# A change to a kernel

A Trainium2 kernel in Tile for eight cores. Each change is traced through the code before it is run; then its result is given, and at the end why.

## The inputs

From the reference program:

~~~python
kernel_name = 'mk_audio_tower_d1_tok_audfeat512_r4_b3d935'
~~~

The reference program's inputs, by name, type and shape, before any split over the cores:

~~~text
x: bfloat16 [64, 125, 64]
L0_tok_W: bfloat16 [128, 320]
L0_tok_b: bfloat16 [128]
L0_tok_gamma: bfloat16 [128]
L0_tok_beta: bfloat16 [128]
L0_attn_Wq: bfloat16 [128, 128]
L0_attn_bq: bfloat16 [128]
L0_attn_Wk: bfloat16 [128, 128]
L0_attn_bk: bfloat16 [128]
L0_attn_Wv: bfloat16 [128, 128]
L0_attn_bv: bfloat16 [128]
L0_attn_Wo: bfloat16 [128, 128]
L0_attn_bo: bfloat16 [128]
L0_ffn_Wr: bfloat16 [128, 4]
L0_ffn_br: bfloat16 [4]
L0_ffn_Wgate: bfloat16 [4, 128, 4]
L0_ffn_bgate: bfloat16 [4, 4]
L0_ffn_W1: bfloat16 [16, 128, 512]
L0_ffn_W3: bfloat16 [16, 128, 512]
L0_ffn_W2: bfloat16 [16, 512, 128]
~~~

## The kernel

This version passes the check below. Parts that the changes do not touch are left out, as marked.

~~~python
import numpy as np
import concourse.bass as bass
from concourse import mybir
F32 = mybir.dt.float32
F16 = mybir.dt.float16
BF = mybir.dt.bfloat16
A = mybir.ActivationFunctionType
O = mybir.AluOpType
X = mybir.AxisListType.X
PSUM = bass.MemoryType.PSUM
NB, T, D, H, E, HID = 8, 121, 128, 8, 16, 512
NT = NB * T
CORES = ("core_a", "core_b", "hbm")
def input_shard_spec():
    return {"x": (CORES, None, None)}
def const_tables():
    c32 = np.zeros((128, 4 * T), np.float32)
    theta = (1.0 / 10000.0 ** (np.arange(0, 16, 2, dtype=np.float32) / 16)).astype(np.float32)
    ang = np.arange(T, dtype=np.float32)[:, None] * theta[None, :]
    ang = np.concatenate([ang, ang], axis=1)
    c32[:, 0:T] = np.tile(np.cos(ang).T, (8, 1))
    c32[:, T:2 * T] = np.tile(np.sin(ang).T, (8, 1))
    c16 = np.zeros((128, 128 + 512), np.float16)
    c16[:, 0:128] = np.eye(128)
    for g in range(4):
        for k in range(4):
            c16[32 * g + k, 128 + 128 * k:128 + 128 * (k + 1)] = 1.0
    c16b = np.zeros((128, 128 + 128 + 48 + 48 * 32), np.float16)
    c16b[:, 0:128] = np.arange(128)[:, None] < np.arange(128)[None, :]
    c16b[:, 128:256] = np.arange(128)[None, :]
    c16b[:, 256:304] = np.arange(48)[None, :]
    tok = np.arange(8)[None, :, None, None] * 128 + np.arange(128)[:, None, None, None]
    c16b[:, 304:] = np.broadcast_to(tok, (128, 8, 4, 48)).reshape(128, -1)
    c16c = np.zeros((128, 1024), np.float16)
    c16c[:] = np.arange(1024)[None, :]
    r32 = np.zeros((128, 16 + 16 + 128), np.float32)
    r32[:, 0:16] = np.arange(16) * 128
    r32[:, 16:32] = 15 * 128 - np.arange(16) * 128
    r32[:, 32:160] = np.tile(np.arange(16) * 128 + 1, 8)
    return c32, c16, c16b, c16c, r32
def kernel(tc, ins, outs):
    nc = tc.nc
    W = {k[3:]: v for k, v in ins.items() if k != "x"}
    c32n, c16n, c16bn, c16cn, r32n = const_tables()
    c16bd = nc.inline_tensor(c16bn, name="tab_f16b")
    c16cd = nc.inline_tensor(c16cn, name="tab_f16c")
    r32d = nc.inline_tensor(r32n, name="tab_r32")
    c32d = nc.inline_tensor(c32n, name="tab_f32")
    c16d = nc.inline_tensor(c16n, name="tab_f16")
    with tc.tile_pool(name="sb", bufs=1) as sb, tc.tile_pool(name="wk", bufs=2) as wk, \
            tc.tile_pool(name="dr", bufs=1, space=bass.MemoryType.DRAM) as dr, \
            tc.tile_pool(name="ps", bufs=1, space=PSUM) as ps:
        def pmm(shape, dt=F32):
            return ps.tile(shape, dt, name="mm", tag="mm", bufs=2)
        def ptr(shape, dt=F32):
            return ps.tile(shape, dt, name="tr", tag="tr", bufs=1)
        def dram(h, off, ap):
# ... lines 58 to 99 stand in the diff
        nc.vector.tensor_copy(out=idb[:], in_=id16)
        id32 = sb.tile([128, 128], F32, name="id32")
        nc.vector.tensor_copy(out=id32[:], in_=id16)
        ones = sb.tile([1, 512], BF, name="ones")
        nc.vector.memset(ones[:], 1.0)
        nc.scalar.preload_act_table_set("natural_log_exp_and_others")
        wT = sb.tile([128, 3, 128], BF, name="wT")
        for c in range(3):
            pt = ptr([128, 128], BF)
            c0 = (0, 128, 192)[c]
            nc.tensor.transpose(pt[:], wt[:, c0:c0 + 128], idb[:])
            nc.scalar.copy(wT[:, c, :], pt[:])
        xT = sb.tile([128, NB, 124], BF, name="xT")
        for hf in range(2):
            pt = pmm([128, 4, 124], BF)
            for j in range(4):
                nc.tensor.transpose(pt[:, j, :], xw[:, hf * 4 + j, :], idb[:124, :124])
            nc.vector.tensor_copy(out=xT[:, hf * 4:hf * 4 + 4, :], in_=pt[:])
        stat = sb.tile([128, 12], F32, name="stat")
        for hf in range(2):
            py = pmm([128, 4, T])
# ... lines 121 to 137 stand in the diff
            for j in range(4):
                b = hf * 4 + j
                nc.tensor.matmul(py[:T, j, :], xT[:, b, 0:T], wT[:, 0, :], start=True, stop=False)
                nc.tensor.matmul(py[:T, j, :], xT[:, b, 2:T + 2], wT[:, 1, :], start=False, stop=False)
                nc.tensor.matmul(py[:T, j, :], xT[64:128, b, 3:T + 3], wT[64:128, 2, :], start=False, stop=False)
                nc.tensor.matmul(py[:T, j, :], ones[0:1, 0:T], rows[0:1, 0, :], start=False, stop=True)
            nc.scalar.activation(h[:T, hf * 4:hf * 4 + 4, :], py[:T], A.Relu)
        w16 = sb.tile([128, 2, 128], F16, name="w16")
        nc.gpsimd.tensor_copy(out=w16[:, 0, :], in_=wqkv[:, 0, :])
        wqv = wqkv[:, 0, :].rearrange("p (h s d) -> p h s d", h=8, s=2)
        wrv = w16[:, 1, :].rearrange("p (h s d) -> p h s d", h=8, s=2)
        nc.gpsimd.tensor_scalar(out=wrv[:, :, 0, :], in0=wqv[:, :, 1, :], scalar1=-1.0, scalar2=None, op0=O.mult)
        nc.gpsimd.tensor_copy(out=wrv[:, :, 1, :], in_=wqv[:, :, 0, :])
        brow = sb.tile([1, 3, 128], F16, name="brow")
        bqv = rows[0:1, 1, :].rearrange("p (h s d) -> p h s d", h=8, s=2)
        brv = brow[0:1, 0, :].rearrange("p (h s d) -> p h s d", h=8, s=2)
        nc.gpsimd.tensor_scalar(out=brv[:, :, 0, :], in0=bqv[:, :, 1, :], scalar1=-1.0, scalar2=None, op0=O.mult)
        nc.gpsimd.tensor_copy(out=brv[:, :, 1, :], in_=bqv[:, :, 0, :])
        wve = sb.tile([128, 2, 128], F16, name="wve")
        bve = sb.tile([1, 2, 128], F16, name="bve")
        nc.gpsimd.memset(wve[:], 0.0)
        nc.gpsimd.memset(bve[:], 0.0)
        wvv = wqkv[:, 1, :].rearrange("p (g s d) -> p g s d", g=4, s=2)
        bvv = rows[0:1, 2, :].rearrange("p (g s d) -> p g s d", g=4, s=2)
        for s in range(2):
            nc.gpsimd.tensor_copy(out=wve[:, s, :].rearrange("p (g s d) -> p g s d", g=4, s=2)[:, :, s, :],
                                  in_=wvv[:, :, s, :])
            nc.gpsimd.tensor_copy(out=bve[:, s, :].rearrange("p (g s d) -> p g s d", g=4, s=2)[:, :, s, :],
                                  in_=bvv[:, :, s, :])
        wv17 = sb.tile([128, H, 17], F16, name="wv17")
        bv17 = sb.tile([1, H, 17], F16, name="bv17")
        nc.gpsimd.memset(wv17[:], 0.0)
        nc.gpsimd.memset(bv17[:], 1.0)
        nc.gpsimd.tensor_copy(out=wv17[:, :, 0:16], in_=wqkv[:, 1, :].rearrange("p (h d) -> p h d", h=8))
        nc.gpsimd.tensor_copy(out=bv17[:, :, 0:16], in_=rows[0:1, 2, :].rearrange("p (h d) -> p h d", h=8))
        wo16 = sb.tile([128, 128], F16, name="wo16")
# ... lines 174 to 179 stand in the diff
            nc.scalar.activation(out, var, A.Ln, bias=eps[:out.shape[0], 0:1])
            nc.scalar.activation(out, out, A.Exp, scale=-0.5)
        mv = sb.tile([128, 2], F32, name="mv")
        nc.vector.bn_aggr(out=mv[:], in_=gst[:].rearrange("p a b -> p (a b)"))
        ss = sb.tile([128, 4], F32, name="ss")
        rsqrt(ss[:, 0:1], mv[:, 1:2])
        nc.vector.tensor_tensor(out=ss[:, 1:2], in0=ss[:, 0:1], in1=gb32[:, 0:1], op=O.mult)
        nc.vector.tensor_tensor(out=ss[:, 2:3], in0=mv[:, 0:1], in1=ss[:, 1:2], op=O.mult)
        nc.vector.tensor_tensor(out=ss[:, 3:4], in0=gb32[:, 1:2], in1=ss[:, 2:3], op=O.subtract)
        pb = ptr([128, 2, 128])
        nc.tensor.matmul(pb[:, 0, :], ss[:, 1:2].to_broadcast([128, 128]), id32[:], start=True, stop=True)
        nc.tensor.matmul(pb[:, 1, :], ss[:, 3:4].to_broadcast([128, 128]), id32[:], start=True, stop=True)
        sbb = sb.tile([128, 2, 128], F32, name="sbb")
        nc.scalar.copy(sbb[:], pb[:])
        hx = sb.tile([128, NB, D], F32, name="hx")
        st1 = sb.tile([128, NB, 6], F32, name="st1")
# ... lines 196 to 303 stand in the diff
            nc.vector.tensor_tensor(out=on[:T].rearrange("p a h d -> p (a h) d"),
# ... lines 305 to 310 stand in the diff
            oT = wk.tile([128, 2, 128], F16, name="oT")
            nc.scalar.copy(oT[:, :, 0:T], pt[:, :, 0:T])
            pw = pmm([128, 2, D])
            for j in range(2):
                nc.tensor.matmul(pw[:T, j, :], oT[:, j, 0:T], wo16[:], start=True, stop=False)
                nc.tensor.matmul(pw[:T, j, :], ones[0:1, 0:T], rows[0:1, 3, :], start=False, stop=True)
            bs = slice(bp * 2, bp * 2 + 2)
            nc.vector.tensor_tensor(out=h1[:T, bs, :], in0=pw[:T], in1=hx[:T, bs, :], op=O.add)
            for b in range(bp * 2, bp * 2 + 2):
                nc.vector.bn_stats(out=st2[:T, b, :], in_=h1[:T, b, :])
                nc.vector.bn_aggr(out=ma2[:T, b, :], in_=st2[:T, b, :])
# ... lines 322 to 341 stand in the diff
        ex = sb.tile([128, NG, 4], F32, name="ex")
        e2 = sb.tile([128, NG, 4], F32, name="e2")
        msk = sb.tile([128, NG, 4], F32, name="msk")
        def col(i):
            return m1[:T, :, i:i + 1]
        def bc(i):
            return m1[:T, :, i:i + 1].to_broadcast([T, NG, 4])
        V = nc.vector
        V.tensor_reduce(out=col(0), in_=l4, axis=X, op=O.max)
        V.tensor_tensor(out=ex[:T], in0=l4, in1=bc(0), op=O.subtract)
        nc.scalar.activation(ex[:T], ex[:T], A.Exp)
        tie = sb.tile([128, 4], mybir.dt.uint32, name="tie")
        for i in range(4):
            nc.gpsimd.memset(tie[:, i:i + 1], 3 - i)
        exi = ex[:T].bitcast(mybir.dt.uint32)
        V.tensor_single_scalar(out=exi, in_=exi, scalar=0xFFFFFFFC, op=O.bitwise_and)
        V.tensor_tensor(out=exi, in0=exi, in1=tie[:T].unsqueeze(1).to_broadcast([T, NG, 4]), op=O.bitwise_or)
        V.tensor_reduce(out=col(1), in_=ex[:T], axis=X, op=O.add)
        V.tensor_reduce(out=col(2), in_=ex[:T], axis=X, op=O.max)
        V.tensor_tensor(out=msk[:T], in0=ex[:T], in1=bc(2), op=O.is_lt)
        V.tensor_tensor(out=e2[:T], in0=ex[:T], in1=msk[:T], op=O.mult)
        V.tensor_reduce(out=col(3), in_=e2[:T], axis=X, op=O.max)
        V.tensor_tensor(out=col(4), in0=col(2), in1=col(3), op=O.add)
        V.tensor_scalar(out=col(5), in0=col(1), scalar1=0.9, scalar2=None, op0=O.mult)
        V.tensor_tensor(out=col(7), in0=col(4), in1=col(5), op=O.is_gt)
        V.tensor_tensor(out=col(5), in0=col(4), in1=col(5), op=O.is_le)
        V.tensor_tensor(out=col(3), in0=col(3), in1=col(5), op=O.mult)
        V.tensor_tensor(out=col(4), in0=col(2), in1=col(3), op=O.add)
        V.scalar_tensor_tensor(out=col(4), in0=col(1), scalar=1e-9, in1=col(4), op0=O.mult, op1=O.add)
        V.reciprocal(col(6), col(4))
        V.tensor_tensor(out=col(7), in0=col(7), in1=col(2), op=O.mult)
        V.tensor_tensor(out=col(7), in0=col(7), in1=col(3), op=O.add)
        V.tensor_tensor(out=msk[:T], in0=ex[:T], in1=bc(7), op=O.is_ge)
        V.tensor_tensor(out=e2[:T], in0=ex[:T], in1=msk[:T], op=O.mult)
        V.tensor_tensor(out=e2[:T], in0=e2[:T], in1=bc(6), op=O.mult)
        tw = sb.tile([128, NB, 4, 4], F32, name="tw")
        e2v = e2[:T].rearrange("p (b g) e -> p b g e", g=5)
        gw = sb.tile([128, NB, 4], F32, name="gw")
        V.tensor_scalar(out=gw[:T], in0=e2v[:, :, 0, :], scalar1=0.5, scalar2=None, op0=O.mult)
        for b in range(NB):
            V.tensor_tensor(out=tw[:T, b], in0=e2v[:, b, 1:5, :],
                            in1=gw[:T, b].unsqueeze(2).to_broadcast([T, 4, 4]), op=O.mult)
        KT, KS = 48, 24
        I32 = mybir.dt.int32
        tri = c16b[:T, 0:128]
        i128 = c16b[:T, 128:256]
        i48 = c16b[:T, 256:304]
        tokt = c16b[:T, 304:304 + 1536].rearrange("p (a k) -> p a k", k=48)
        ones16 = sb.tile([128, 128], F16, name="ones16")
        nc.gpsimd.memset(ones16[:], 1.0)
        twf = tw[:T].rearrange("p b g e -> p b (g e)")
        mk = sb.tile([128, NB, E], F16, name="mk")
        V.tensor_single_scalar(out=mk[:T], in_=twf, scalar=0.0, op=O.is_gt)
        prk = pmm([128, NB + 1, E])
# ... lines 396 to 398 left out
        for b in range(NB - 1):
            nc.tensor.matmul(prk[:, b + 1:NB, :], ones16[:T],
                             mk[:T, b:b + 1, :].to_broadcast([T, NB - 1 - b, E]), start=False, stop=(b == NB - 2))
        cni = sb.tile([128, E], I32, name="cni")
        ov = sb.tile([128, 3, E], F32, name="ov")
        V.tensor_scalar(out=cni[:], in0=prk[:, NB, :], scalar1=127.0, scalar2=128.0, op0=O.add, op1=O.max)
        V.tensor_single_scalar(out=cni[:], in_=cni[:], scalar=7, op=O.arith_shift_right)
        V.tensor_scalar(out=ov[:, 0, :], in0=cni[:], scalar1=-1.0, scalar2=128.0, op0=O.add, op1=O.mult)
        V.tensor_tensor_scan(out=ov[:, 1, :], data0=ones16[:, 0:E], data1=ov[:, 0, :], initial=0.0, op0=O.mult, op1=O.add)
        V.tensor_tensor(out=ov[:, 2, :], in0=ov[:, 1, :], in1=ov[:, 0, :], op=O.subtract)
        V.tensor_tensor(out=ov[:, 2, :], in0=ov[:, 2, :], in1=r32[:, 16:32], op=O.add)
        eof = sb.tile([1, 32, E], F32, name="eof")
        eo = sb.tile([1, 33], F32, name="eo")
        eoi = sb.tile([1, 33], I32, name="eoi")
        ovb = sb.tile([1, E], F32, name="ovb")
        V.tensor_scalar(out=ovb[:], in0=ov[0:1, 1, :], scalar1=1.0 / 128, scalar2=None, op0=O.mult)
        V.tensor_tensor(out=eof[:], in0=ovb[:].unsqueeze(1).to_broadcast([1, 32, E]),
                        in1=c16b[0:1, 256:288].unsqueeze(2).to_broadcast([1, 32, E]), op=O.is_le)
        V.tensor_reduce(out=eo[0:1, 0:32], in_=eof[:], axis=X, op=O.add)
        V.tensor_copy(out=eo[0:1, 32:33], in_=ovb[0:1, E - 1:E])
        V.tensor_scalar(out=eoi[0:1, 0:32], in0=eo[0:1, 0:32], scalar1=float(E - 1), scalar2=None, op0=O.min)
        V.tensor_copy(out=eoi[0:1, 32:33], in_=eo[0:1, 32:33])
        key = sb.tile([128, NB, E], F32, name="key")
        kg = sb.tile([128, NB, E], F32, name="kg")
        V.tensor_scalar(out=kg[:T], in0=prk[:T, 0:NB, :], scalar1=128.0, scalar2=None, op0=O.is_ge)
        V.tensor_tensor(out=kg[:T], in0=kg[:T], in1=ov[:T, 2, :].unsqueeze(1).to_broadcast([T, NB, E]), op=O.mult)
        V.tensor_tensor(out=key[:T], in0=prk[:T, 0:NB, :], in1=r32[:T, 32:160].rearrange("p (b e) -> p b e", b=NB), op=O.add)
        V.tensor_tensor(out=key[:T], in0=key[:T], in1=kg[:T], op=O.add)
        V.tensor_tensor(out=key[:T], in0=key[:T], in1=mk[:T], op=O.mult)
        kx = sb.tile([128, NB, 8], F32, name="kx")
        for b in range(NB):
            V.max(out=kx[:T, b, :], in_=key[:T, b, :])
        kw = sb.tile([128, NB, 4, E], F32, name="kw")
        for j in range(4):
            V.tensor_tensor(out=kw[:T, :, j, :], in0=key[:T], in1=kx[:T, :, j:j + 1].to_broadcast([T, NB, E]), op=O.is_equal)
            V.tensor_tensor(out=kw[:T, :, j, :], in0=kw[:T, :, j, :], in1=twf, op=O.mult)
        wp = sb.tile([128, NB, 4], F32, name="wp")
        V.tensor_reduce(out=wp[:T], in_=kw[:T], axis=X, op=O.add)
        wph = sb.tile([128, NB, 4], F16, name="wph")
        V.tensor_scalar(out=wph[:T], in0=wp[:T], scalar1=1024.0, scalar2=None, op0=O.mult)
        kd = sb.tile([128, NB, 4], I32, name="kd")
        ki = sb.tile([128, NB, 4], I32, name="ki")
        ks = sb.tile([128, NB * 4], F32, name="ks")
        kt = sb.tile([128, NB * 4], F16, name="kt")
        V.tensor_scalar(out=kd[:T], in0=kx[:T, :, 0:4], scalar1=-1.0, scalar2=None, op0=O.add)
        V.tensor_single_scalar(out=ki[:T], in_=kd[:T], scalar=127, op=O.bitwise_and)
        V.tensor_copy(out=ks[:T], in_=ki[:T].rearrange("p b j -> p (b j)"))
        V.tensor_single_scalar(out=ki[:T], in_=kd[:T], scalar=7, op=O.arith_shift_right)
        V.tensor_copy(out=kt[:T], in_=ki[:T].rearrange("p b j -> p (b j)"))
        ohs = sb.tile([128, NB * 4, 128], F16, name="ohs")
        for i in range(NB * 4):
            V.tensor_scalar(out=ohs[:T, i, :], in0=i128, scalar1=ks[:T, i:i + 1], scalar2=None, op0=O.is_equal)
        oht = sb.tile([128, NB * 4, 2, KT], F16, name="oht")
        oeq = sb.tile([128, NB * 4, KT], F16, name="oeq")
        V.tensor_tensor(out=oeq[:T], in0=kt[:T].unsqueeze(2).to_broadcast([T, NB * 4, KT]),
                        in1=i48.unsqueeze(1).to_broadcast([T, NB * 4, KT]), op=O.is_equal)
        V.tensor_tensor(out=oht[:T, :, 0, :], in0=oeq[:T], in1=tokt, op=O.mult)
        V.tensor_tensor(out=oht[:T, :, 1, :], in0=oeq[:T],
                        in1=wph[:T].rearrange("p b j -> p (b j)").unsqueeze(2).to_broadcast([T, NB * 4, KT]), op=O.mult)
        psl = pmm([128, 2, KT])
        for i in range(NB * 4):
            nc.tensor.matmul(psl[:], ohs[:T, i, :], oht[:T, i], start=(i == 0), stop=(i == NB * 4 - 1))
        sidx = sb.tile([128, KT], mybir.dt.uint32, name="sidx")
        stok = sb.tile([128, KT], F32, name="stok")
        swt = sb.tile([128, KT], F32, name="swt")
        V.tensor_copy(out=sidx[:], in_=psl[:, 0, :])
        V.tensor_copy(out=stok[:], in_=psl[:, 0, :])
        V.tensor_scalar(out=swt[:], in0=psl[:, 1, :], scalar1=1.0 / 1024, scalar2=None, op0=O.mult)
# ... lines 467 to 473 stand in the diff
            if k < E:
                w1k, w3k, w2k = w1[:, k, :], w3[:, k, :], w2[:, k]
            else:
                er = nc.values_load(eoi[0:1, k - E:k - E + 1], engines=[mybir.EngineType.SP], min_val=0, max_val=E - 1)
                wd = wk.tile([128, 3, HID], BF, name="wd", bufs=3)
                nc.sync.dma_start(out=wd[:, 0, :], in_=W["ffn_W1"][bass.ds(er, 1)].rearrange("e d h -> d (e h)"))
# ... lines 480 to 489 stand in the diff
                nc.tensor.matmul(pa[:, c, :], w1k[:, c:HID:4], xgT[:], start=True, stop=True)
            for c in range(4):
                nc.tensor.matmul(pb2[:, c, :], w3k[:, c:HID:4], xgT[:], start=True, stop=True)
            sa = wk.tile([128, 4, 128], BF, name="sa", bufs=3)
            nc.scalar.activation(sa[:], pa[:], A.Silu)
            hT = wk.tile([128, 4, 128], BF, name="hT", bufs=3)
            V.tensor_tensor(out=hT[:], in0=pb2[:], in1=sa[:], op=O.mult)
# ... lines 497 to 515 stand in the diff
        for hf in range(2):
            V.tensor_tensor(out=h1[:T, hf * 4:hf * 4 + 4, :], in0=acc[hf][:T], in1=h1[:T, hf * 4:hf * 4 + 4, :], op=O.add)
        mine = sb.tile([128, NB * D], BF, name="mine")
        nc.vector.memset(mine[96:128], 0.0)
        nc.vector.tensor_copy(out=mine[:T].rearrange("p (b d) -> p b d", b=NB), in_=h1[:T])
        every = sb.tile([128, 8, NB * D], BF, name="every")
        with tc.collective(replica_groups=[list(range(8))], shared_outs=[every[:]], sems=1) as cc:
            (recv,) = cc.sems
            inc = cc.remote_dma_broadcast_einops(every[:], mine[:], remote_sem=recv, repeat="R p f -> S p R f")
            cc.wait_inc(recv, inc, acquire=[every[:]])
        for r in range(8):
            (nc.sync if r % 2 else nc.scalar).dma_start(
                out=outs[0][r * NB:(r + 1) * NB].rearrange("b t d -> t b d"),
                in_=every[:T, r, :].rearrange("p (b d) -> p b d", b=NB))
~~~

## The check

Each version is built for the chip and then run in the instruction-level simulator with its race detector on. The run must end, and the outputs must be finite and agree with the reference within bounds. A version can fail by a data race, a semaphore race, a deadlock, NaN or inf, wrong values, a read of memory that it has not written, or a refusal by the build. The simulator fills memory that was never written with NaN and refuses most reads of bytes that still belong to an earlier tile. Tile gives a tile its slot at its first write; tiles of one tag take their slots in the order in which the code first writes them, while other ready work may be reordered; a deadlock over slots is found when the kernel is built.

## Change 1, to the kernel above

~~~diff
--- before.py
+++ after.py
@@ -58,42 +58,31 @@
             return bass.AP(h[:].tensor if not hasattr(h, "name") else h, off, ap)
         xw = sb.tile([124, NB, 128], BF, name="xw")
         xs = ins["x"][:, :, :]
+        wt = sb.tile([128, 320], BF, name="wt")
+        c16 = sb.tile([128, 640], F16, name="c16")
+        c32 = sb.tile([128, 4 * T], F32, name="c32")
+        tb = sb.tile([128, 1], BF, name="tb")
+        gb = sb.tile([128, 2], BF, name="gb")
+        rows = sb.tile([1, 6, 128], BF, name="rows")
+        wqkv = sb.tile([128, 3, 128], BF, name="wqkv")
+        wrt = sb.tile([128, 20], BF, name="wrt")
+        c16b = sb.tile([128, 128 + 128 + 48 + 48 * 32], F16, name="c16b")
+        c16c = sb.tile([128, 1024], F16, name="c16c")
+        r32 = sb.tile([128, 160], F32, name="r32")
         nc.sync.dma_start(out=xw[:], in_=bass.AP(xs.tensor, xs.offset, [[64, 124], [125 * 64, NB], [1, 128]]))
-        wt = sb.tile([128, 320], BF, name="wt")
         nc.scalar.dma_start(out=wt[:], in_=W["tok_W"][:, :])
-        c16 = sb.tile([128, 640], F16, name="c16")
         nc.scalar.dma_start(out=c16[:], in_=c16d[:, :])
-        c32 = sb.tile([128, 4 * T], F32, name="c32")
+        nc.sync.dma_start(out=tb[:], in_=W["tok_b"][:].unsqueeze(1))
+        nc.gpsimd.dma_start(out=rows[0:1, 0, :], in_=W["tok_b"][:].unsqueeze(0))
+        for i, k in enumerate(["attn_Wq", "attn_Wv", "attn_Wo"]):
+            nc.sync.dma_start(out=wqkv[:, i, :], in_=W[k][:, :])
+        for i, k in enumerate(["attn_bq", "attn_bv", "attn_bo"]):
+            nc.gpsimd.dma_start(out=rows[0:1, 1 + i, :], in_=W[k][:].unsqueeze(0))
+        nc.sync.dma_start(out=gb[:, 0:1], in_=W["tok_gamma"][:].unsqueeze(1))
+        nc.sync.dma_start(out=gb[:, 1:2], in_=W["tok_beta"][:].unsqueeze(1))
         nc.sync.dma_start(out=c32[:], in_=c32d[:, :])
-        rows = sb.tile([1, 6, 128], BF, name="rows")
-        for i, k in enumerate(["tok_b", "attn_bq", "attn_bv", "attn_bo"]):
-            nc.sync.dma_start(out=rows[0:1, i, :], in_=W[k][:].unsqueeze(0))
-        nc.sync.dma_start(out=rows[0:1, 4, 0:4], in_=W["ffn_br"][:].unsqueeze(0))
-        nc.sync.dma_start(out=rows[0:1, 4, 4:20], in_=W["ffn_bgate"][:, :].flatten().unsqueeze(0))
-        gb = sb.tile([128, 2], BF, name="gb")
-        nc.scalar.dma_start(out=gb[:, 0:1], in_=W["tok_gamma"][:].unsqueeze(1))
-        nc.scalar.dma_start(out=gb[:, 1:2], in_=W["tok_beta"][:].unsqueeze(1))
-        wqkv = sb.tile([128, 3, 128], BF, name="wqkv")
-        for i, k in enumerate(["attn_Wq", "attn_Wv", "attn_Wo"]):
-            nc.scalar.dma_start(out=wqkv[:, i, :], in_=W[k][:, :])
-        wrt = sb.tile([128, 20], BF, name="wrt")
-        nc.sync.dma_start(out=wrt[:, 0:4], in_=W["ffn_Wr"][:, :])
-        nc.sync.dma_start(out=wrt[:, 4:20].rearrange("p (g e) -> p g e", g=4),
-                          in_=W["ffn_Wgate"][:, :, :].rearrange("g d e -> d g e"))
-        w1 = sb.tile([128, E, HID], BF, name="w1")
-        w3 = sb.tile([128, E, HID], BF, name="w3")
-        w2 = sb.tile([128, E, 4, D], BF, name="w2")
-        for e0 in range(0, E, 4):
-            nc.sync.dma_start(out=w1[:, e0:e0 + 4, :], in_=W["ffn_W1"][e0:e0 + 4].rearrange("e d h -> d e h"))
-            nc.sync.dma_start(out=w3[:, e0:e0 + 4, :], in_=W["ffn_W3"][e0:e0 + 4].rearrange("e d h -> d e h"))
-            nc.sync.dma_start(out=w2[:, e0:e0 + 4, :, :],
-                              in_=W["ffn_W2"][e0:e0 + 4].rearrange("e (p c) d -> p e c d", c=4))
-        c16b = sb.tile([128, 128 + 128 + 48 + 48 * 32], F16, name="c16b")
-        nc.sync.dma_start(out=c16b[:], in_=c16bd[:, :])
-        c16c = sb.tile([128, 1024], F16, name="c16c")
-        nc.sync.dma_start(out=c16c[:], in_=c16cd[:, :])
-        r32 = sb.tile([128, 160], F32, name="r32")
-        nc.sync.dma_start(out=r32[:], in_=r32d[:, :])
+        nc.gpsimd.dma_start(out=rows[0:1, 4, 0:4], in_=W["ffn_br"][:].unsqueeze(0))
+        nc.gpsimd.dma_start(out=rows[0:1, 4, 4:20], in_=W["ffn_bgate"][:, :].flatten().unsqueeze(0))
         x2d = dr.tile([NB * 128, D], F16, name="x2d")
         id16 = c16[:, 0:128]
         idb = sb.tile([128, 128], BF, name="idb")
@@ -121,17 +110,36 @@
             bs = slice(hf * 4, hf * 4 + 4)
             nc.tensor.matmul(py[:], wT[:, 0, :], xT[:, bs, 0:T], start=True, stop=False)
             nc.tensor.matmul(py[:], wT[:, 1, :], xT[:, bs, 2:T + 2], start=False, stop=False)
-            nc.tensor.matmul(py[:], wT[64:128, 2, :], xT[64:128, bs, 3:T + 3], start=False, stop=False)
-            nc.tensor.matmul(py[:].rearrange("p a b -> p (a b)"), rows[0:1, 0, :], ones[0:1, 0:4 * T],
-                             start=False, stop=True)
+            nc.tensor.matmul(py[:], wT[64:128, 2, :], xT[64:128, bs, 3:T + 3], start=False, stop=True)
             yr = wk.tile([128, 4 * T], F32, name="yr")
-            nc.scalar.activation(yr[:], py[:].rearrange("p a b -> p (a b)"), A.Relu)
+            nc.scalar.activation(yr[:], py[:].rearrange("p a b -> p (a b)"), A.Relu, bias=tb[:, 0:1])
             nc.vector.bn_stats(out=stat[:, hf * 6:hf * 6 + 6], in_=yr[:])
         gst = sb.tile([128, 8, 12], F32, name="gst")
         with tc.collective(replica_groups=[list(range(8))], shared_outs=[gst[:]], sems=1) as cc:
             (recv,) = cc.sems
             inc = cc.remote_dma_broadcast_einops(gst[:], stat[:], remote_sem=recv, repeat="R p f -> S p R f")
             cc.wait_inc(recv, inc, acquire=[gst[:]])
+        w1 = sb.tile([128, E, HID], BF, name="w1")
+        w3 = sb.tile([128, E, HID], BF, name="w3")
+        w2 = sb.tile([128, E, 4, D], BF, name="w2")
+        nc.gpsimd.tensor_copy(out=c16b[:, 0:1], in_=gst[:, 0, 0:1])
+        nc.gpsimd.tensor_copy(out=c16c[:, 0:1], in_=gst[:, 0, 0:1])
+        nc.gpsimd.tensor_copy(out=r32[:, 0:1], in_=gst[:, 0, 0:1])
+        nc.gpsimd.tensor_copy(out=wrt[:, 0:20:19], in_=gst[:, 0, 0:2])
+        for w in (w1, w3):
+            nc.gpsimd.tensor_copy(out=w[:, 0:E:4, 0], in_=gst[:, 0, 0:4])
+        nc.gpsimd.tensor_copy(out=w2[:, 0:E:4, 0, 0], in_=gst[:, 0, 0:4])
+        nc.sync.dma_start(out=wrt[:, 0:4], in_=W["ffn_Wr"][:, :])
+        nc.sync.dma_start(out=wrt[:, 4:20].rearrange("p (g e) -> p g e", g=4),
+                          in_=W["ffn_Wgate"][:, :, :].rearrange("g d e -> d g e"))
+        nc.sync.dma_start(out=c16b[:], in_=c16bd[:, :])
+        nc.sync.dma_start(out=c16c[:], in_=c16cd[:, :])
+        nc.sync.dma_start(out=r32[:], in_=r32d[:, :])
+        for e0 in range(0, E, 4):
+            nc.sync.dma_start(out=w1[:, e0:e0 + 4, :], in_=W["ffn_W1"][e0:e0 + 4].rearrange("e d h -> d e h"))
+            nc.sync.dma_start(out=w3[:, e0:e0 + 4, :], in_=W["ffn_W3"][e0:e0 + 4].rearrange("e d h -> d e h"))
+            nc.sync.dma_start(out=w2[:, e0:e0 + 4, :, :],
+                              in_=W["ffn_W2"][e0:e0 + 4].rearrange("e (p c) d -> p e c d", c=4))
         h = sb.tile([128, NB, D], F32, name="h")
         for hf in range(2):
             py = pmm([128, 4, D])
@@ -174,6 +182,11 @@
         nc.gpsimd.tensor_copy(out=wo16[:], in_=wqkv[:, 2, :])
         gb32 = sb.tile([128, 2], F32, name="gb32")
         nc.gpsimd.tensor_copy(out=gb32[:], in_=gb[:])
+        pc = ptr([128, 4])
+        for i, r in enumerate([rows[0:1, 1, :], brow[0:1, 0, :], bve[0:1, 0, :], bve[0:1, 1, :]]):
+            nc.tensor.matmul(pc[:, i:i + 1], r, ones[0:1, 0:1], start=True, stop=True)
+        bcol = sb.tile([128, 4], F32, name="bcol")
+        nc.scalar.copy(bcol[:], pc[:])
         eps = sb.tile([128, 1], F32, name="eps")
         nc.vector.memset(eps[:], 1e-5)
         def rsqrt(out, var):
@@ -196,108 +209,115 @@
         ma1 = sb.tile([128, NB, 2], F32, name="ma1")
         r1 = sb.tile([128, NB, 4], F32, name="r1")
         xn = sb.tile([128, NB, D], F16, name="xn")
-        xnT = sb.tile([128, NT + 8], F16, name="xnT")
-        nc.gpsimd.memset(xnT[:, NT:NT + 8], 0.0)
-        for hf in range(2):
-            bs = slice(hf * 4, hf * 4 + 4)
-            nc.vector.tensor_tensor(out=h[:T, bs, :], in0=h[:T, bs, :],
-                                    in1=sbb[:T, 0, :].unsqueeze(1).to_broadcast([T, 4, D]), op=O.mult)
-            nc.vector.tensor_tensor(out=h[:T, bs, :], in0=h[:T, bs, :],
-                                    in1=sbb[:T, 1, :].unsqueeze(1).to_broadcast([T, 4, D]), op=O.add)
-            for b in range(hf * 4, hf * 4 + 4):
-                nc.vector.bn_stats(out=st1[:T, b, :], in_=h[:T, b, :])
-                nc.vector.bn_aggr(out=ma1[:T, b, :], in_=st1[:T, b, :])
-            rsqrt(r1[:T, bs, 0:1], ma1[:T, bs, 1:2])
-            nc.vector.tensor_scalar(out=r1[:T, bs, 1:2], in0=r1[:T, bs, 0:1], scalar1=1.0, scalar2=None, op0=O.add)
-            nc.vector.scalar_tensor_tensor(out=r1[:T, bs, 2:3], in0=ma1[:T, bs, 0:1], scalar=-1.0,
-                                           in1=r1[:T, bs, 0:1], op0=O.mult, op1=O.mult)
-            pt = pmm([128, 4, T + 1], F16)
-            for j in range(4):
-                b = hf * 4 + j
-                nc.vector.tensor_scalar(out=xn[:T, b, :], in0=h[:T, b, :], scalar1=r1[:T, b, 0:1],
-                                        scalar2=r1[:T, b, 2:3], op0=O.mult, op1=O.add)
-                nc.gpsimd.tensor_scalar(out=hx[:T, b, :], in0=h[:T, b, :], scalar1=r1[:T, b, 1:2],
-                                        scalar2=r1[:T, b, 2:3], op0=O.mult, op1=O.add)
-                nc.tensor.transpose(pt[:, j, 0:T], xn[:T, b, :], id16[:T, :T])
-            nc.scalar.copy(xnT[:, hf * 4 * T:(hf + 1) * 4 * T].rearrange("p (a b) -> p a b", a=4), pt[:, :, 0:T])
-        qT = sb.tile([128, NT], F16, name="qT")
-        vT = sb.tile([128, 2, NT + 8], F16, name="vT")
-        nc.gpsimd.memset(vT[:, :, NT:NT + 8], 0.0)
+        xnT = sb.tile([128, NB, 128], F16, name="xnT")
+        nc.gpsimd.memset(xnT[:, :, T:128], 0.0)
+        qT = sb.tile([128, NB, 128], F16, name="qT")
+        nc.gpsimd.memset(qT[:, :, T:128], 0.0)
+        vT = sb.tile([128, 2, NB, 128], F16, name="vT")
+        nc.gpsimd.memset(vT[:, :, :, T:128], 0.0)
         vt = sb.tile([128, NB, H * 17], F16, name="vt")
-        for hf in range(2):
-            ts = slice(hf * 4 * T, (hf + 1) * 4 * T)
-            pr = []
-            for r in range(2):
-                pq = pmm([128, 4, T])
-                f = pq[:].rearrange("p a b -> p (a b)")
-                nc.tensor.matmul(f, w16[:, r, :], xnT[:, ts], start=True, stop=False)
-                nc.tensor.matmul(f, rows[0:1, 1, :] if r == 0 else brow[0:1, 0, :], ones[0:1, 0:4 * T],
-                                 start=False, stop=True)
-                qq = wk.tile([128, 4, T], F32, name="qq", bufs=4)
-                nc.vector.tensor_tensor(out=qq[:], in0=pq[:],
-                                        in1=c32[:, r * T:(r + 1) * T].unsqueeze(1).to_broadcast([128, 4, T]), op=O.mult)
-                pr.append(qq)
-            nc.gpsimd.tensor_tensor(out=qT[:, ts], in0=pr[0][:].rearrange("p a b -> p (a b)"),
-                                    in1=pr[1][:].rearrange("p a b -> p (a b)"), op=O.add)
-            for s in range(2):
-                pv = pmm([128, 4 * T])
-                nc.tensor.matmul(pv[:], wve[:, s, :], xnT[:, ts], start=True, stop=False)
-                nc.tensor.matmul(pv[:], bve[0:1, s, :], ones[0:1, 0:4 * T], start=False, stop=True)
-                nc.scalar.copy(vT[:, s, ts], pv[:])
-            for j in range(4):
-                b = hf * 4 + j
-                pv = pmm([128, H * 17])
-                nc.tensor.matmul(pv[:], xnT[:, b * T:b * T + 128], wv17[:].rearrange("p a b -> p (a b)"),
-                                 start=True, stop=False)
-                nc.tensor.matmul(pv[:], ones[0:1, 0:128], bv17[:].rearrange("p a b -> p (a b)"), start=False, stop=True)
-                nc.scalar.copy(vt[:T, b, :], pv[:T])
         h1 = sb.tile([128, NB, D], F32, name="h1")
         st2 = sb.tile([128, NB, 6], F32, name="st2")
         ma2 = sb.tile([128, NB, 2], F32, name="ma2")
         r2 = sb.tile([128, NB, 2], F32, name="r2")
         x2 = sb.tile([128, NB, D], F16, name="x2")
-        x2T = sb.tile([128, NT + 8], F16, name="x2T")
-        nc.gpsimd.memset(x2T[:, NT:NT + 8], 0.0)
         lg = sb.tile([128, NB, 20], F32, name="lg")
-        for bp in range(NB // 2):
-            ets = []
+        mxs = [sb.tile([128, 4, 32], F16, name="mx%d" % i) for i in range(2)]
+        for m in mxs:
+            nc.gpsimd.memset(m[:], 0.0)
+        eTs = [[sb.tile([128, 4 * T + 8], F16, name="eT%d_%d" % (i, g)) for g in range(4)] for i in range(2)]
+        for i in range(2):
+            for g in range(4):
+                nc.gpsimd.memset(eTs[i][g][:, 4 * T:4 * T + 8], 0.0)
+        def pre_ln(hf, eng):
+            bs = slice(hf * 4, hf * 4 + 4)
+            eng.tensor_tensor(out=h[:T, bs, :], in0=h[:T, bs, :],
+                              in1=sbb[:T, 0, :].unsqueeze(1).to_broadcast([T, 4, D]), op=O.mult)
+            eng.tensor_tensor(out=h[:T, bs, :], in0=h[:T, bs, :],
+                              in1=sbb[:T, 1, :].unsqueeze(1).to_broadcast([T, 4, D]), op=O.add)
+            for b in range(hf * 4, hf * 4 + 4):
+                nc.vector.bn_stats(out=st1[:T, b, :], in_=h[:T, b, :])
+                nc.vector.bn_aggr(out=ma1[:T, b, :], in_=st1[:T, b, :])
+            rsqrt(r1[:T, bs, 0:1], ma1[:T, bs, 1:2])
+            nc.vector.scalar_tensor_tensor(out=r1[:T, bs, 2:3], in0=ma1[:T, bs, 0:1], scalar=-1.0,
+                                           in1=r1[:T, bs, 0:1], op0=O.mult, op1=O.mult)
+            nc.gpsimd.tensor_scalar(out=r1[:T, bs, 1:2], in0=r1[:T, bs, 0:1], scalar1=1.0, scalar2=None, op0=O.add)
+            pt = pmm([128, 4, T + 1], F16)
+            for j in range(4):
+                b = hf * 4 + j
+                if j % 2 == 0:
+                    nc.vector.tensor_scalar(out=xn[:T, b, :], in0=h[:T, b, :], scalar1=r1[:T, b, 0:1],
+                                            scalar2=r1[:T, b, 2:3], op0=O.mult, op1=O.add)
+                else:
+                    nc.scalar.activation(xn[:T, b, :], h[:T, b, :], A.Identity, bias=r1[:T, b, 2:3], scale=r1[:T, b, 0:1])
+                nc.tensor.transpose(pt[:, j, 0:T], xn[:T, b, :], id16[:T, :T])
+            nc.scalar.copy(xnT[:, bs, 0:T], pt[:, :, 0:T])
+            for j in range(4):
+                b = hf * 4 + j
+                nc.gpsimd.tensor_scalar(out=hx[:T, b, :], in0=h[:T, b, :], scalar1=r1[:T, b, 1:2],
+                                        scalar2=r1[:T, b, 2:3], op0=O.mult, op1=O.add)
+        def pre_qv(hf):
+            bs = slice(hf * 4, hf * 4 + 4)
+            pr = []
+            for r in range(2):
+                pq = pmm([128, 4, T])
+                nc.tensor.matmul(pq[:], w16[:, r, :], xnT[:, bs, 0:T], start=True, stop=True)
+                qq = wk.tile([128, 4, T], F32, name="qq", bufs=4)
+                nc.vector.scalar_tensor_tensor(out=qq[:], in0=pq[:], scalar=bcol[:, r:r + 1],
+                                               in1=c32[:, r * T:(r + 1) * T].unsqueeze(1).to_broadcast([128, 4, T]),
+                                               op0=O.add, op1=O.mult)
+                pr.append(qq)
+            nc.vector.tensor_tensor(out=qT[:, bs, 0:T], in0=pr[0][:], in1=pr[1][:], op=O.add)
+            for s in range(2):
+                pv = pmm([128, 4, T])
+                nc.tensor.matmul(pv[:], wve[:, s, :], xnT[:, bs, 0:T], start=True, stop=True)
+                nc.scalar.activation(vT[:, s, bs, 0:T], pv[:], A.Identity, bias=bcol[:, 2 + s:3 + s])
+        def pre_vt(hf):
+            for j in range(4):
+                b = hf * 4 + j
+                pv = pmm([128, H * 17])
+                nc.tensor.matmul(pv[:], xnT[:, b, :], wv17[:].rearrange("p a b -> p (a b)"),
+                                 start=True, stop=False)
+                nc.tensor.matmul(pv[:], ones[0:1, 0:128], bv17[:].rearrange("p a b -> p (a b)"), start=False, stop=True)
+                nc.scalar.copy(vt[:T, b, :], pv[:T])
+        def att_a(bp):
             for g in range(4):
                 rs = slice(32 * g, 32 * g + 32)
                 s1 = ps.tile([128, 4, T], F32, name="s1", tag="s1", bufs=2)
                 for j in range(2):
                     b = bp * 2 + j
                     for s in range(2):
-                        nc.tensor.matmul(s1[:T, j * 2 + s, :], qT[rs, b * T:(b + 1) * T], vT[rs, s, b * T:(b + 1) * T],
+                        nc.tensor.matmul(s1[:, j * 2 + s, :], qT[rs, b, :], vT[rs, s, b, 0:T],
                                          start=True, stop=True)
-                mx = wk.tile([128, 4], F16, name="mx", bufs=3)
-                nc.vector.tensor_reduce(out=mx[:T, :], in_=s1[:T], axis=X, op=O.max)
-                pm = ptr([128, T], F16)
-                nc.tensor.transpose(pm[32 * g:32 * g + 4, :], mx[:T, :], id16[:T, :T])
-                mT = wk.tile([128, T], F16, name="mT", bufs=3)
-                nc.vector.tensor_scalar(out=mT[32 * g:32 * g + 4, :], in0=pm[32 * g:32 * g + 4, :], scalar1=-1.0,
-                                        scalar2=None, op0=O.mult)
+                nc.vector.tensor_reduce(out=mxs[bp % 2][:T, g, 0:4], in_=s1[:T], axis=X, op=O.max)
+        def att_b(bp):
+            pm = ptr([128, T], F16)
+            nc.tensor.transpose(pm[:], mxs[bp % 2][:T].rearrange("p g k -> p (g k)"), id16[:T, :T])
+            mT = wk.tile([128, T], F16, name="mT", bufs=2)
+            nc.scalar.activation(mT[:], pm[:], A.Copy, scale=-1.0)
+            for g in range(4):
+                rs = slice(32 * g, 32 * g + 32)
                 sT = ps.tile([128, 4, T], F32, name="sT", tag="sT", bufs=2)
                 for j in range(2):
                     b = bp * 2 + j
                     for s in range(2):
                         k = j * 2 + s
-                        nc.tensor.matmul(sT[:, k, :], vT[rs, s, b * T:b * T + 128], qT[rs, b * T:(b + 1) * T],
+                        nc.tensor.matmul(sT[:, k, :], vT[rs, s, b, :], qT[rs, b, 0:T],
                                          start=True, stop=False)
                         nc.tensor.matmul(sT[:, k, :], c16[32 * g:32 * g + 4, 128 + 128 * k:256 + 128 * k],
                                          mT[32 * g:32 * g + 4, :], start=False, stop=True)
-                eT = wk.tile([128, 4 * T + 8], F16, name="eT", bufs=6)
-                nc.gpsimd.memset(eT[:, 4 * T:4 * T + 8], 0.0)
-                nc.scalar.activation(eT[:T, 0:4 * T], sT[:T].rearrange("p a b -> p (a b)"), A.Exp, scale=0.25)
-                ets.append(eT)
+                nc.scalar.activation(eTs[bp % 2][g][:T, 0:4 * T], sT[:T].rearrange("p a b -> p (a b)"), A.Exp, scale=0.25)
+        ons = {}
+        def att_c1(bp):
             po = ps.tile([128, 2, H, 17], F32, name="po", tag="po", bufs=1)
-            for j in range(2):
-                b = bp * 2 + j
-                for g in range(4):
+            for g in range(4):
+                for j in range(2):
+                    b = bp * 2 + j
                     for s in range(2):
                         k = j * 2 + s
                         hd = 2 * g + s
-                        nc.tensor.matmul(po[:, j, hd, :], ets[g][:T, k * T:k * T + 128], vt[:T, b, hd * 17:hd * 17 + 17],
-                                         start=True, stop=True)
+                        nc.tensor.matmul(po[:, j, hd, :], eTs[bp % 2][g][:T, k * T:k * T + 128],
+                                         vt[:T, b, hd * 17:hd * 17 + 17], start=True, stop=True)
             rc = wk.tile([128, 2, H], F32, name="rc")
             nc.vector.reciprocal(rc[:T], po[:T, :, :, 16])
             on = wk.tile([128, 2, H, 16], F16, name="on")
@@ -305,6 +325,9 @@
                                     in0=po[:T].rearrange("p a h d -> p (a h) d")[:, :, 0:16],
                                     in1=rc[:T].rearrange("p a h -> p (a h)").unsqueeze(2).to_broadcast([T, 16, 16]),
                                     op=O.mult)
+            ons[bp] = on
+        def att_c2(bp):
+            on = ons[bp]
             pt = pmm([128, 2, 128], F16)
             for j in range(2):
                 nc.tensor.transpose(pt[:, j, 0:T], on[:T, j].rearrange("p h d -> p (h d)"), id16[:T, :T])
@@ -322,20 +345,53 @@
             rsqrt(r2[:T, bs, 0:1], ma2[:T, bs, 1:2])
             nc.vector.scalar_tensor_tensor(out=r2[:T, bs, 1:2], in0=ma2[:T, bs, 0:1], scalar=-1.0,
                                            in1=r2[:T, bs, 0:1], op0=O.mult, op1=O.mult)
+            for j in range(2):
+                b = bp * 2 + j
+                if j:
+                    nc.scalar.activation(x2[:T, b, :], h1[:T, b, :], A.Identity, bias=r2[:T, b, 1:2], scale=r2[:T, b, 0:1])
+                else:
+                    nc.vector.tensor_scalar(out=x2[:T, b, :], in0=h1[:T, b, :], scalar1=r2[:T, b, 0:1],
+                                            scalar2=r2[:T, b, 1:2], op0=O.mult, op1=O.add)
+            nc.sync.dma_start(out=x2d[bp * 256:bp * 256 + 256, :].rearrange("(b t) d -> t b d", b=2)[:T],
+                              in_=x2[:T, bs, :])
+        def att_c3(bp):
+            bs = slice(bp * 2, bp * 2 + 2)
             pt = pmm([128, 2, T + 1], F16)
             for j in range(2):
-                b = bp * 2 + j
-                nc.scalar.activation(x2[:T, b, :], h1[:T, b, :], A.Identity, bias=r2[:T, b, 1:2], scale=r2[:T, b, 0:1])
-                nc.tensor.transpose(pt[:, j, 0:T], x2[:T, b, :], id16[:T, :T])
-            nc.vector.tensor_copy(out=x2T[:, bp * 2 * T:(bp + 1) * 2 * T].rearrange("p (a b) -> p a b", a=2), in_=pt[:, :, 0:T])
-            nc.sync.dma_start(out=x2d[bp * 256:bp * 256 + 256, :].rearrange("(b t) d -> t b d", b=2)[:T],
-                              in_=x2[:T, bs, :])
+                nc.tensor.transpose(pt[:, j, 0:T], x2[:T, bp * 2 + j, :], id16[:T, :T])
+            x2T = wk.tile([128, 2, T + 1], F16, name="x2T")
+            nc.scalar.copy(x2T[:, :, 0:T], pt[:, :, 0:T])
             pl = ptr([128, 2, 20])
             for j in range(2):
-                b = bp * 2 + j
-                nc.tensor.matmul(pl[:T, j, :], x2T[:, b * T:b * T + T], wrt[:], start=True, stop=False)
+                nc.tensor.matmul(pl[:T, j, :], x2T[:, j, 0:T], wrt[:], start=True, stop=False)
                 nc.tensor.matmul(pl[:T, j, :], ones[0:1, 0:T], rows[0:1, 4, 0:20], start=False, stop=True)
             nc.vector.tensor_copy(out=lg[:T, bs, :], in_=pl[:T])
+        pre_ln(0, nc.vector)
+        pre_qv(0)
+        att_a(0)
+        pre_ln(1, nc.gpsimd)
+        att_a(1)
+        att_b(0)
+        pre_vt(0)
+        pre_qv(1)
+        att_b(1)
+        att_c1(0)
+        att_a(2)
+        pre_vt(1)
+        att_c2(0)
+        att_b(2)
+        att_c1(1)
+        att_a(3)
+        att_c2(1)
+        att_c3(0)
+        att_b(3)
+        att_c1(2)
+        att_c3(1)
+        att_c2(2)
+        att_c1(3)
+        att_c3(2)
+        att_c2(3)
+        att_c3(3)
         NG = NB * 5
         l4 = lg[:T].rearrange("p b (g e) -> p (b g) e", e=4)
         m1 = sb.tile([128, NG, 8], F32, name="m1")
@@ -467,7 +523,8 @@
         nov = nc.values_load(eoi[0:1, 32:33], min_val=0, max_val=30)
         acc = [ps.tile([128, 4, D], F32, name="acc0", tag="tr", bufs=1),
                ps.tile([128, 4, D], F32, name="acc1", tag="po", bufs=1)]
-        def expert_tile(k):
+        st = {}
+        def stage_load(k):
             xg = wk.tile([128, D], F16, name="xg", bufs=4)
             nc.gpsimd.indirect_dma_start(out=xg[:], out_offset=None, in_=x2d[:, :],
                                          in_offset=bass.IndirectOffsetOnAxis(ap=sidx[:, k:k + 1], axis=0))
@@ -480,10 +537,15 @@
                 nc.sync.dma_start(out=wd[:, 1, :], in_=W["ffn_W3"][bass.ds(er, 1)].rearrange("e d h -> d (e h)"))
                 nc.sync.dma_start(out=wd[:, 2, :], in_=W["ffn_W2"][bass.ds(er, 1)].rearrange("e (p c) d -> p (e c d)", c=4))
                 w1k, w3k, w2k = wd[:, 0, :], wd[:, 1, :], wd[:, 2, :].rearrange("p (c d) -> p c d", c=4)
+            st[k] = [xg, w1k, w3k, w2k]
+        def stage_x(k):
             pt = pmm([128, 128], F16)
-            nc.tensor.transpose(pt[:], xg[:], id16)
+            nc.tensor.transpose(pt[:], st[k][0][:], id16)
             xgT = wk.tile([128, 128], F16, name="xgT", bufs=3)
             nc.scalar.copy(xgT[:], pt[:])
+            st[k].append(xgT)
+        def stage_gu(k):
+            xg, w1k, w3k, w2k, xgT = st[k]
             pa = ps.tile([128, 4, 128], F32, name="pa", tag="s1", bufs=2)
             pb2 = ps.tile([128, 4, 128], F32, name="pb2", tag="sT", bufs=2)
             for c in range(4):
@@ -497,19 +559,36 @@
             qk = wk.tile([128, 8, 128], BF, name="qk", bufs=3)
             V.tensor_scalar(out=qk[:].rearrange("p b t -> p (b t)"), in0=c16c[:], scalar1=stok[:, k:k + 1], scalar2=None,
                             op0=O.is_equal)
+            st[k] += [hT, qk]
+        def stage_down(k):
+            w2k, hT = st[k][3], st[k][5]
             py = pmm([128, D])
             for c in range(4):
                 nc.tensor.matmul(py[:], hT[:, c, :], w2k[:, c, :], start=(c == 0), stop=(c == 3))
             yk = wk.tile([128, D], BF, name="yk", bufs=3)
             nc.scalar.activation(yk[:], py[:], A.Copy, scale=swt[:, k:k + 1])
+            st[k].append(yk)
+        def stage_comb(k):
+            qk, yk = st[k][6], st[k][7]
             for b in range(NB):
-                nc.tensor.matmul(acc[b // 4][:, b % 4, :], qk[:, b, :], yk[:], start=(k == 0 and b % 4 == 0), stop=(k == KS - 1 and b % 4 == 3))
-        for k in range(KS):
-            expert_tile(k)
+                nc.tensor.matmul(acc[b // 4][:, b % 4, :], qk[:, b, :], yk[:], start=(k == 0 and b % 4 == 0),
+                                 stop=(k == KS - 1 and b % 4 == 3))
+        def run(k0, k1):
+            for k in range(k0, k1 + 4):
+                if k < k1:
+                    stage_load(k)
+                if k0 <= k - 1 < k1:
+                    stage_x(k - 1)
+                if k0 <= k - 2 < k1:
+                    stage_gu(k - 2)
+                if k0 <= k - 3 < k1:
+                    stage_down(k - 3)
+                if k0 <= k - 4 < k1:
+                    stage_comb(k - 4)
+        run(0, KS)
         def more(k):
             with tc.If(nov > k - E):
-                for kk in range(k, min(k + 4, 46)):
-                    expert_tile(kk)
+                run(k, min(k + 4, 46))
                 if k + 4 < 46:
                     more(k + 4)
         more(KS)
~~~

### Trace

1. The hunks, in order.
 - Loads: the `sb` tiles are named earlier. `tb` is new, several loads move between the sync, scalar and gpsimd queues, and the expert, router and table loads leave this place.
 - Stats: the bias matmul becomes `bias=tb[:, 0:1]`. After the collective, gpsimd copies from `gst` touch `c16b`, `c16c`, `r32`, `wrt`, `w1`, `w3`, `w2`, and then the DMAs fill them.
 - `pc` (tag `tr`) and `bcol` are new.
 - Attention: `xnT`, `qT`, `vT` become padded per batch, `mxs` and `eTs` are persistent, and the work is cut into functions called in a skewed order.
 - Experts: `expert_tile` becomes five stages run with a skew by `run`, also inside `tc.If`.

2. Gate copies: does any leave stray bytes? `wrt[:, 0:20:19]` names columns 0 and 19. The DMAs write 0:4 and 4:20, so both are overwritten. `w1[:, 0:E:4, 0]` names experts 0, 4, 8, 12 at element 0, shape [128, 4], matching `gst[:, 0, 0:4]`. Each of the four DMAs covers one of them. `w2[:, 0:E:4, 0, 0]` is the same. `c16b`, `c16c` and `r32` are rewritten whole. Copy and DMA overlap in one tile, so Tile orders them write after write. `gst` is acquired before the copies. Closed: the final bytes are the DMA's.

3. Does the later load starve an earlier reader? `wrt` is first read in `att_c3`, `c16b` after routing, `c16c` in the experts, and `w1` in `stage_gu`. All come after the new DMAs in the code. `c16`, `c32` and `rows` are still loaded before use; `rows` parts 0, 1 to 3 and 4 are all written by gpsimd DMAs.

4. `tb` is a BF16 [128, 1] bias on ScalarE. Channel is the partition in `py[:]`, so the bias per partition equals the removed rank-one matmul. The `stop=True` moves to the third matmul. The Trainium skill lets a bias be a per-partition pointer; on a bf16 pointer specifically for ScalarE it is less explicit than for VectorE. Nothing printed refuses it; a small doubt remains.

5. `pc`: four matmuls with K=1, N=1, into columns 0 to 3 of one bank, each start and stop. A later start clears written-bits, not data, and nothing accumulates afterwards, so the four columns stand. The sources `rows[0:1, 1]`, `brow[0:1, 0]` and `bve` 0 and 1 are written above. Tag `tr` holds one slot: `pc` is read by `nc.scalar.copy(bcol[:], pc[:])` before `pb`. No cycle, since `pc` does not depend on `pb`.

6. `pre_ln(1, nc.gpsimd)`: operands `h` and `sbb` are SBUF, legal for GpSimd. `r1` column 1 is also SBUF. `xn` for odd j uses ScalarE `Identity` with scale and bias, the same formula.

7. `pre_qv`: `(pq + bcol) * c32` equals the old biased product times the table. There is one PSUM input, `pq`; `c32` and the scalar are SBUF. The `qT` sum moves to VectorE on SBUF tiles. `vT` bias columns are 2 and 3, matching `bve` s=0 and 1.

8. Padding: are bytes T:128 ever read unwritten? `qT[rs, b, :]`, `vT[rs, s, b, :]` and `xnT[:, b, :]` read 128 columns; gpsimd memsets fill T:128 for all eight batches, and 0:T is written per half. For `eTs`, k=3 reads 363 to 490 of 492, with 484 to 491 zeroed; k=0 reads 0 to 127, all written by the `Exp`. Rows are limited to `:T`. Closed.

9. `mxs`: memset to zero, with columns 32g to 32g+3 set by the reduce. One transpose of [T, 128] gives `pm` with row 32g+k holding max k of group g, exactly the rows `mT[32 * g:32 * g + 4, :]` that are used. With T=121, an odd count of 2-byte elements zeroes one half-word after the row, which is inside the bank and unread.

10. Call order against slots. `mxs[0]`: `att_a(0)`, `att_b(0)`, then `att_a(2)`, `att_b(2)`; `mxs[1]`: a(1), b(1), a(3), b(3). `eTs[0]`: b(0), c1(0), then b(2), c1(2); `eTs[1]`: b(1), c1(1), then b(3), c1(3). No overwrite comes before its read. `vt` for batches 4 to 7 comes from `pre_vt(1)` before `att_c1(2)`; `qT` of half 1 comes from `pre_qv(1)` before `att_a(2)`. `on` has two slots and c2 follows each c1 before the second next. `po` is read inside c1. The `tr` tiles run pm(0), pm(1), pm(2), pl(0), pm(3), pl(1), pl(2), pl(3), each consumed within its own function. Banks: 2+1+2+2+1 = 8, unchanged.

11. Row tiles: could two row groups write one bank at once? Each `s1` and `sT` tile belongs to one g. With two slots, g=2 takes g=0's bank only after its VectorE or ScalarE reader. The K=4 matmul sits in the same row group as its K=32 partner. Closed.

12. Expert ring counts. `xg` 4 slots: load k, read at trip k+1. `xgT` 3: trips k+1, k+2. `hT` 3: k+2, k+3. `qk` 3: k+2 to k+4; at trip k+4 `stage_gu(k+2)` takes the third slot, so it fits. `yk` 3: k+3, k+4.

13. `wd` has 3 slots, written at trip k and last read by `stage_down(k)` at trip k+3, where `stage_load(k+3)` is written first. Is that a cycle? Take k=16: the load of 19 wants the slot of 16, freed by `stage_down(16)` later in the code. Down(16) needs hT(16) from trip 18 and a `mm` slot after pt(18). pt(18) needs xg(18), loaded at trip 18; the preceding `mm` tiles are consumed by ScalarE. gu(17) needs wd(17), already loaded. None of these needs wd(19) or anything behind it on the SP queue. Since other ready work may be reordered ahead, the load simply waits. Inside an `If` with k=24 to 27, wd(27) waits on down(24), both in the same block, with the same argument. It closes, though it is the tightest point.

14. `run` drains all stages: for k0=0, k1=24 the last trip 27 does comb(23), which sets stop on b%4==3. comb(0) is first with start. In the last If, 44 and 45 run, trips to 49. Accumulation order over k is kept. `acc0` takes `tr` after pl(3).

15. Space growth is a few KiB: `eTs` about 7.9 KB against 5.9 KB earlier, and padded tiles well under 1 KB together.

16. Weighing: values, padding and slots all trace through. The riskiest access is the `wd` write for tile k+3, closed by `stage_down(k)` being independent of it and free to run first. The BF16 bias is a lesser doubt. The forecast is a pass.

Verdict before the run: it passes the check (chance of passing: 75 in 100).

### Result

The version passed the check.

## Why change 1 passed

A near version read memory that it had not written, or went out of bounds:

~~~text
concourse.bass_interp.WorkerFailure: Worker process crashed during simulation: 1 (exit code 1), 2 (exit code 1), 3 (exit code 1), 4 (exit code 1), 5 (exit code 1), 6 (exit code 1), 7 (exit code 1), 8 (exit code 1)
Worker 1 raised RuntimeError: Attempt to read data for sbuf tensor qT_303 (id: 50) accessed memory that's partially uninitialized
(The other workers' errors are in this exception's `raised`, and on stderr.)
~~~

From that version to this one (the hunks that bear on the fault; 3 others are left out):

~~~diff
--- before.py
+++ after.py
@@ -210,10 +210,10 @@
         r1 = sb.tile([128, NB, 4], F32, name="r1")
         xn = sb.tile([128, NB, D], F16, name="xn")
-        xnT = sb.tile([128, NT + 8], F16, name="xnT")
-        nc.gpsimd.memset(xnT[:, NT:NT + 8], 0.0)
-        qT = sb.tile([128, NT + 8], F16, name="qT")
-        nc.gpsimd.memset(qT[:, NT:NT + 8], 0.0)
-        vT = sb.tile([128, 2, NT + 8], F16, name="vT")
-        nc.gpsimd.memset(vT[:, :, NT:NT + 8], 0.0)
+        xnT = sb.tile([128, NB, 128], F16, name="xnT")
+        nc.gpsimd.memset(xnT[:, :, T:128], 0.0)
+        qT = sb.tile([128, NB, 128], F16, name="qT")
+        nc.gpsimd.memset(qT[:, :, T:128], 0.0)
+        vT = sb.tile([128, 2, NB, 128], F16, name="vT")
+        nc.gpsimd.memset(vT[:, :, :, T:128], 0.0)
         vt = sb.tile([128, NB, H * 17], F16, name="vt")
         h1 = sb.tile([128, NB, D], F32, name="h1")
@@ -268,15 +268,14 @@
                                                op0=O.add, op1=O.mult)
                 pr.append(qq)
-            nc.vector.tensor_tensor(out=qT[:, ts], in0=pr[0][:].rearrange("p a b -> p (a b)"),
-                                    in1=pr[1][:].rearrange("p a b -> p (a b)"), op=O.add)
+            nc.vector.tensor_tensor(out=qT[:, bs, 0:T], in0=pr[0][:], in1=pr[1][:], op=O.add)
             for s in range(2):
-                pv = pmm([128, 4 * T])
-                nc.tensor.matmul(pv[:], wve[:, s, :], xnT[:, ts], start=True, stop=True)
-                nc.scalar.activation(vT[:, s, ts], pv[:], A.Identity, bias=bcol[:, 2 + s:3 + s])
+                pv = pmm([128, 4, T])
+                nc.tensor.matmul(pv[:], wve[:, s, :], xnT[:, bs, 0:T], start=True, stop=True)
+                nc.scalar.activation(vT[:, s, bs, 0:T], pv[:], A.Identity, bias=bcol[:, 2 + s:3 + s])
         def pre_vt(hf):
             for j in range(4):
                 b = hf * 4 + j
                 pv = pmm([128, H * 17])
-                nc.tensor.matmul(pv[:], xnT[:, b * T:b * T + 128], wv17[:].rearrange("p a b -> p (a b)"),
+                nc.tensor.matmul(pv[:], xnT[:, b, :], wv17[:].rearrange("p a b -> p (a b)"),
                                  start=True, stop=False)
                 nc.tensor.matmul(pv[:], ones[0:1, 0:128], bv17[:].rearrange("p a b -> p (a b)"), start=False, stop=True)
@@ -289,5 +288,5 @@
                     b = bp * 2 + j
                     for s in range(2):
-                        nc.tensor.matmul(s1[:, j * 2 + s, :], qT[rs, b * T:b * T + 128], vT[rs, s, b * T:(b + 1) * T],
+                        nc.tensor.matmul(s1[:, j * 2 + s, :], qT[rs, b, :], vT[rs, s, b, 0:T],
                                          start=True, stop=True)
                 nc.vector.tensor_reduce(out=mxs[bp % 2][:T, g, 0:4], in_=s1[:T], axis=X, op=O.max)
~~~

`att_a` now feeds 128 query columns to the matmul, and the new call order runs `att_a(1)` before `pre_qv(1)`. So when `att_a(1)` reads batches 2 and 3, only half 0 of `qT` (batches 0 to 3) has been computed.

The per-batch layout keeps this right. `qT` is `[128, NB, 128]`, and `nc.gpsimd.memset(qT[:, :, T:128], 0.0)` gives each batch its own zero tail. `qT[rs, b, :]` therefore needs nothing from the next batch.

The near version kept `qT` flat. Batch 3 read `qT[rs, b * T:b * T + 128]`, columns 363 to 490. `pre_qv(0)` had written 0 to 483, and the memset covered only 968 to 975. Columns 484 to 490, seven of them, belong to batch 4 and come from `pre_qv(1)`, later in the code. The message names `qT` as "partially uninitialized"; the batch is inferred, since it prints no columns.

The kernel before the change read only `b * T:(b + 1) * T` of `qT`, and finished both halves before attention. The deciding rule, that unwritten bytes may as a rule not be read, is the checker's. The stray columns reach only rows 121 to 127 of `s1`, and the reduce reads `s1[:T]`; a chip run of the near version is not run.

The trace in hindsight. Step 8 decided it: the memsets fill T:128 "for all eight batches", and the data columns are written per half. It did not spell out that `att_a(1)` precedes `pre_qv(1)`, the order that makes the separate tails necessary; step 10 mentioned only `pre_qv(1)` before `att_a(2)`. Step 16 ranked the `wd` ring as riskiest, while the near run broke at `qT`. The pass settles, for the build and simulator, the BF16 bias doubt of step 4 and the `wd` slot question of step 13. It settles nothing about the chip.

To carry over. When a reordering starts one half's consumer before the other half's producer, check every read widened past its own block: a flat layout makes it borrow the next block's columns, which may not be written yet, while a zeroed tail per block does not.
